# A change to a kernel

A Trainium2 kernel in raw Bass for eight cores. Each change is traced through the code before it is run; then its result is given, and at the end why.

## The inputs

From the reference program:

~~~python
kernel_name = 'mk_decoder_preln_d1_seqx_r8_0b6122'
~~~

The reference program's inputs, by name, type and shape, before any split over the cores:

~~~text
x: float32 [4, 256, 128]
ctx_1024: float32 [4, 1601, 128]
L0_attn_P_q: float32 [16, 128, 64]
L0_attn_P_k: float32 [16, 128, 64]
L0_attn_P_v: float32 [16, 128, 64]
L0_attn_P_o: float32 [16, 128, 64]
L0_xattn_Wq: float32 [128, 1024]
L0_xattn_bq: float32 [1024]
L0_xattn_Wk: float32 [128, 1024]
L0_xattn_bk: float32 [1024]
L0_xattn_Wv: float32 [128, 1024]
L0_xattn_bv: float32 [1024]
L0_xattn_Wo: float32 [1024, 128]
L0_xattn_bo: float32 [128]
L0_xattn_ln_gamma: float32 [128]
L0_xattn_ln_beta: float32 [128]
L0_ffn_w_gate: int32 [384, 128]
L0_ffn_w_up: int32 [384, 128]
L0_ffn_w_down: int32 [128, 384]
~~~

## The kernel

This version passes the check below. Parts that the changes do not touch are left out, as marked.

~~~python
from contextlib import ExitStack
import concourse.bass as bass
from concourse import mybir
ALU = mybir.AluOpType
ACT = mybir.ActivationFunctionType
AX = mybir.AxisListType
F32 = mybir.dt.float32
F32R = mybir.dt.float32r
BF16 = mybir.dt.bfloat16
I32 = mybir.dt.int32
EPS = 1e-5
MASKED = -1e30
CORES = 8
P = 128
def decoder_layer(nc, x, mask, ctx_t, ctx_k, pq, pk, pv, po, wq, bq_t, wk_t, bk_t, wv_t, bv_t, wo, bo, gamma, beta,
                  w_gate_t, w_up_t, w_down_t, out):
    SQ, D = x.shape
    SK = ctx_t.shape[1]
    HV = pv.shape[1]
    DK = 64
    H = HV // DK
    NP = H // 2
    KT = -(-SK // P)
    KL = SK - (KT - 1) * P
    FT = KT - 1
    SKP = SK + SK % 2
    BANK = 512
    CUTS = (0, BANK, 2 * BANK, 2 * BANK + (SK - 2 * BANK) // 4 * 2, SK)
    CH = len(CUTS) - 1
    HID = w_gate_t.shape[1]
    HT = HID // P
    TEMP = 1.0 / float(DK) ** 0.5
    SHARP = float(DK) ** 0.5
    GROUPS = H // 4
    with ExitStack() as ctx:
        def sb(name, shape, dt=F32):
            return ctx.enter_context(nc.sbuf_tensor(name, shape, dt))
        def pb(name, shape):
            return ctx.enter_context(nc.psum_tensor(name, shape, F32))
        def sem(name):
            return ctx.enter_context(nc.semaphore(name))
        w_pq, w_pk, w_pv = sb("w_pq", [P, HV]), sb("w_pk", [P, HV]), sb("w_pv", [P, HV])
        w_po = sb("w_po", [P, NP, D])
        w_wq = sb("w_wq", [P, HV])
        w_wk = sb("w_wk", [P, NP, D])
        w_wv = sb("w_wv", [P, NP, D])
        w_wo = sb("w_wo", [P, NP, D])
        bq_c, bk_c, bv_c = sb("bq_c", [P, NP]), sb("bk_c", [P, NP]), sb("bv_c", [P, NP])
# ... lines 49 to 52 left out
        ctx_raw = sb("ctx_raw", [P, SKP])
        keys_raw = sb("keys_raw", [P, KT, D])
        ident = sb("ident", [P, P])
# ... lines 56 to 59 left out
        bk_heads, bq_heads = sb("bk_heads", [P, NP, 2]), sb("bq_heads", [P, 2])
# ... lines 61 to 63 left out
        w_vo = sb("w_vo", [P, H, D])
        gate_w, up_w = sb("gate_w", [P, HID]), sb("up_w", [P, HID])
        down_w = sb("down_w", [P, HT, D])
        ctx_hi, ctx_lo = sb("ctx_hi", [P, SKP], F32R), sb("ctx_lo", [P, SKP], F32R)
        keys_hi, keys_lo = sb("keys_hi", [P, KT, D], F32R), sb("keys_lo", [P, KT, D], F32R)
        x_in = sb("x_in", [P, 2, D])
# ... lines 70 to 80 left out
        head_ones = sb("head_ones", [P, 2])
        qs = sb("qs", [P, NP, P])
        q_c = sb("q_c", [P, NP, P])
        qf_hi, qf_lo = sb("qf_hi", [P, H, P], F32R), sb("qf_lo", [P, H, P], F32R)
        t_bk, t_bk8 = sb("t_bk", [P, H]), sb("t_bk8", [P, H])
        mx, mx3, nb, ebias = sb("mx", [P, H, CH]), sb("mx3", [P, H]), sb("nb", [P, H]), sb("ebias", [P, H])
        spare = sb("spare", [P, 1])
        sums, sum1, rsum = sb("sums", [P, H, CH]), sb("sum1", [P, H]), sb("rsum", [P, H])
# ... lines 89 to 95 stand in the diff
        o_self_t = probs[:, 1, 0:HV].rearrange("p (c n) -> p c n", c=NP)
        ps_s = pb("ps_s", [P, 4, 512])
        ps_t = [pb("ps_t0", [P, 512]), pb("ps_t1", [P, 512])]
        ps_zy = pb("ps_zy", [P, 2, 512])
        ps_z, ps_y = ps_zy[:, 0, :], ps_zy[:, 1, :]
        x_got, mask_got = sem("x_got"), sem("mask_got")
        pq_got, pk_got, pv_got, po_got = sem("pq_got"), sem("pk_got"), sem("pv_got"), sem("po_got")
        wq_got, wk_got, wv_got, wo_got = sem("wq_got"), sem("wk_got"), sem("wv_got"), sem("wo_got")
        ctx_got, keys_got = sem("ctx_got"), sem("keys_got")
        bias_got, rows_got, ffn_got = sem("bias_got"), sem("rows_got"), sem("ffn_got")
# ... lines 106 to 112 stand in the diff
        var_done, rstd_done = sem("var_done"), sem("rstd_done")
        xn0_done, xt0_mm, warm_done, xt0_dve = sem("xn0_done"), sem("xt0_mm"), sem("warm_done"), sem("xt0_dve")
        xn_done, xt_mm, xt_cp = sem("xn_done"), sem("xt_mm"), sem("xt_cp")
        qs_mm, ks_mm, qs_done, ks_done = sem("qs_mm"), sem("ks_mm"), sem("qs_done"), sem("ks_done")
# ... lines 117 to 124 stand in the diff
        g1_done = sem("g1_done")
        t_mm, t_done = sem("t_mm"), sem("t_done")
        qf_mm, qfhi_done, qflo_done = sem("qf_mm"), sem("qfhi_done"), sem("qflo_done")
        s_mm, ebias_done, exp_done = sem("s_mm"), sem("ebias_done"), sem("exp_done")
        pt_mm, pthi_done, ptlo_done = sem("pt_mm"), sem("pthi_done"), sem("ptlo_done")
        av_mm, z_cp, zlast_cp, y_mm, y_added = (sem(n) for n in ("av_mm", "z_cp", "zlast_cp", "y_mm", "y_added"))
# ... lines 131 to 136 stand in the diff
        QF_PARTS = [(0, 0, 1), (1, 0, 1), (0, 1, 3), (1, 1, 3), (0, 4, 4), (1, 4, 4)]
        def qf_bank(part):
            return ps_t[part][:, :] if part < 2 else ps_zy[:, part % 2, :]
        def qf_part(part):
            a, p0, n = QF_PARTS[part]
            src = qf_bank(part)[:, 0:n * P].rearrange("p (c n) -> p c n", n=P)
            heads = slice(2 * p0 + a, 2 * (p0 + n - 1) + a + 1, 2)
            return src, qf_hi[:, heads, :], qf_lo[:, heads, :]
        def qf_parts_for(h):
            return max(i + 1 for i, (a, p0, n) in enumerate(QF_PARTS) if a == h % 2 and p0 <= h // 2 < p0 + n)
        def logit_bank(g):
# ... lines 148 to 155 stand in the diff
        def vo_bank(n, a):
            return (ps_s[:, a, :], ps_zy[:, a, :])[n]
        def y_last(a):
# ... lines 159 to 168 stand in the diff
        def group_tiles(g):
            return range(4 * g, min(4 * g + 4, KT))
        def tile_keys(i):
            return P if i < FT else KL
        def turned_group(u, g):
            j, a, n = u // 2, u % 2, tile_keys(4 * g)
            tiles = slice(group_tiles(g).start, group_tiles(g).stop)
# ... lines 176 to 180 left out
        def _(sp):
            def load(s, dst, src):
                sp.dma_start(dst, src).then_inc(s, 16)
            load(x_got, x_in[:, :, :], x.rearrange("(t p) d -> p t d", p=P))
# ... lines 185 to 195 stand in the diff
            load(wo_got, w_wo[:, :, :], wo.rearrange("(c p) d -> p c d", p=P))
            load(wk_got, w_wk[:, :, :], wk_t)
            load(keys_got, keys_raw[:, 0:FT, :], ctx_k[0:FT * P].rearrange("(i p) d -> p i d", p=P))
            load(keys_got, keys_raw[0:KL, FT, :], ctx_k[FT * P:SK])
            load(rows_got, bo_row[:, :], bo.partition_broadcast(P))
# ... lines 201 to 209 left out
        def _(pool):
            steps = [0]
            def then(ins):
                steps[0] += 1
                ins.then_inc(pool_step, 1)
                pool.wait_ge(pool_step, steps[0])
# ... lines 216 to 224 left out
            pool.tensor_copy(ident_b[:, :], ident[:, :]).then_inc(identb_done, 1)
# ... lines 226 to 228 left out
            pool.memset(head_ones[DK:P, 1:2], 1.0).then_inc(ones_done, 1)
            pool.wait_ge(ones_done, 1)
            then(pool.memset(bk_heads[:, :, :], 0.0))
            then(pool.memset(bq_heads[:, :], 0.0))
            pool.memset(ctx_raw[:, SK:SKP], 0.0).then_inc(pad_done, 1)
            pool.wait_ge(pad_done, 1)
            inverse_root(0, 2)
# ... lines 236 to 252 stand in the diff
                cols = slice(CUTS[k], CUTS[k + 1] if k < CH - 1 else SKP)
                pool.tensor_tensor(ctx_lo[:, cols], ctx_raw[:, cols], ctx_hi[:, cols].bitcast(F32),
                                   ALU.subtract).then_inc(ctx_split, 1)
                pool.wait_ge(ctx_split, k + 1)
            own_products(0)
            pool.wait_ge(ctxhi_done, 1)
            context_rest(0)
            context_rest(1)
# ... lines 261 to 266 stand in the diff
                pool.wait_ge(keyshi_done, k + 1)
                pool.tensor_tensor(keys_lo[0:rows, tiles, :], keys_raw[0:rows, tiles, :],
                                   keys_hi[0:rows, tiles, :].bitcast(F32), ALU.subtract).then_inc(keys_split, 1)
                pool.wait_ge(keys_split, k + 1)
            then(pool.memset(ones[:, :], 1.0))
            pool.wait_ge(wo_got, 16)
# ... lines 273 to 275 left out
            while half:
                ins = pool.tensor_tensor(bv_wo[:, 0:half, :], bv_wo[:, 0:half, :], bv_wo[:, half:2 * half, :], ALU.add)
# ... lines 278 to 281 left out
            pool.wait_ge(bv_done, 1)
            pool.wait_ge(ffn_got, 48)
            for k, (scaled, whole) in enumerate(((gate_w[:, :], gate_int[:, :]), (up_w[:, :], up_int[:, :]),
# ... lines 285 to 290 stand in the diff
        @block.tensor
        def _(pe):
            def fold_values(first, last):
                for p in range(first, last):
                    for a in range(2):
                        rows = slice(a * DK, (a + 1) * DK)
                        mm = pe.matmul(vo_bank(p // 4, a)[:, p % 4 * P:(p % 4 + 1) * P], w_wv[rows, p, :],
                                       w_wo[rows, p, :], start=True, stop=True)
                    mm.then_inc(fold_mm, 1)
# ... lines 300 to 306 left out
            def stay_warm(n, bank):
                for _k in range(n):
                    pe.matmul(bank[:, 0:P], warm[:, :], warm[:, :], start=True, stop=True)
# ... lines 310 to 319 left out
            def self_q(n):
                for p in range(4 * n, 4 * n + 4):
                    mm = pe.matmul(ps_t[n][:, (p % 4) * P:(p % 4 + 1) * P], w_pq[:, p * P:(p + 1) * P], xt0[:, 0:P],
                                   start=True, stop=True)
                mm.then_inc(qs_mm, 1)
            def self_k(n):
                for p in range(2 * n, 2 * n + 2):
                    dst, cols = ps_s[:, n, (p % 2) * SQ:(p % 2 + 1) * SQ], slice(p * P, (p + 1) * P)
                    mm = pe.matmul(dst, w_pk[:, cols], xt0[:, :], start=True, stop=True)
                mm.then_inc(ks_mm, 1)
            def logits(g):
                banks = logit_bank(g)
                for j in range(2):
                    p = 2 * g + j
                    for a in range(2):
                        rows = slice(a * DK, (a + 1) * DK)
                        mm = pe.matmul(banks[:, a, j, :], qs[rows, p, :], ks[rows, p, :], start=False, stop=(j == 1))
                        if j == 1:
                            mm.then_inc(logit_mm, 1)
            def masks(g):
                for a in range(2):
                    mask_logits(logit_bank(g)[:, a])
            def diagonal(k):
# ... lines 343 to 349 stand in the diff
                pe.wait_ge(qs_done, n + 1)
                pe.matmul(ps_t[n][:, :], xt0[:, 0:P], w_pv[:, n * BANK:(n + 1) * BANK], start=True,
                          stop=True).then_inc(vs_mm, 1)
# ... lines 353 to 413 stand in the diff
            pe.wait_ge(bk_done, 1)
            for a in range(2):
# ... lines 416 to 443 stand in the diff
                                   start=True, stop=True)
                mm.then_inc(t_mm, 1)
            def scores(u, c):
# ... lines 447 to 459 stand in the diff
                pe.wait_ge(exp_done, CH * u + chunks_for(g))
                if TG * u + g >= 2:
                    pe.wait_ge(ptlo_done, TG * u + g - 1)
                for i in group_tiles(g):
                    n = tile_keys(i)
                    mm = pe.transpose(ps_t[g % 2][0:n, (i % 4) * P:(i % 4 + 1) * P], probs[:, u % 2, i * P:i * P + n],
                                      ident[:, :])
                mm.then_inc(pt_mm, 1)
            def context_sum(j, s, z, first, last):
# ... lines 469 to 472 left out
                return pe.matmul(z, c[0:n, i, :], pt[0:n, j % 2, i, :, :].rearrange("p a n -> p (a n)"),
                                 start=first, stop=last)
            def weigh(j, first, last):
# ... lines 476 to 483 stand in the diff
                if first < last == AV_STEPS:
                    pe.wait_ge(ptlo_done, TG * (2 * j + 2))
                for s in range(first, last):
                    mm = context_sum(j, s, ps_z[:, 0:2 * P], s == 0, s == AV_STEPS - 1)
                    if s == AV_STEPS - 1:
                        mm.then_inc(av_mm, 1)
            def project(j):
                pe.wait_ge(z_cp, j + 1)
                pe.wait_ge(vo_cp, 4)
                pe.wait_ge(y_added, j + 1)
                for a in range(2):
                    mm = pe.matmul(ps_y[:, a * P:(a + 1) * P], z_sb[:, j % 2, a, :], w_vo[:, 2 * j + a, :],
                                   start=True, stop=True)
                mm.then_inc(y_mm, 1)
            AV_STEPS = 3 * KT
# ... lines 499 to 520 stand in the diff
                    if j >= 0:
                        weigh(j, AV_CUTS[4 * (u % 2) + k], AV_CUTS[4 * (u % 2) + k + 1])
# ... lines 523 to 555 stand in the diff
                    turn(u, 0)
                    some(1)
# ... lines 558 to 560 left out
                    last = NP - 1
# ... lines 562 to 571 left out
                    for s in range(3 * FT, AV_STEPS):
                        mm = context_sum(last, s, z_last, False, s == AV_STEPS - 1)
# ... lines 574 to 599 left out
        def _(act):
            def copy_vo(first, last, a):
                bank = vo_bank(first // 4, a)
# ... lines 603 to 611 left out
            def exp_self(g, i):
                act.wait_ge(nmax_done, 2 * g + i // 2 + 1)
                logit = logit_bank(g)[:, i // 2, i % 2, :]
                act.activation(logit, logit, ACT.Exp, bias=nmx[:, 4 * g + i:4 * g + i + 1],
                               accum_out=sums_s[:, 4 * g + i:4 * g + i + 1]).then_inc(es_done, 1)
            def exp_diagonal(k):
                heads = slice(k * H // 2, (k + 1) * H // 2)
                act.wait_ge(gap_done, k + 1)
                act.activation(e_diag[:, heads], gap[:, heads], ACT.Exp).then_inc(ediag_done, 1)
            act.wait_ge(xt0_mm, 2)
# ... lines 622 to 642 stand in the diff
            def cross_bias(p, src):
                act.activation(q_c[:, p, :], src, ACT.Identity, bias=bq_c[:, p:p + 1]).then_inc(qc_act, 1)
            def round_queries(part):
                act.wait_ge(qf_mm, part + 1)
                src, hi, _lo = qf_part(part)
                if part < 2:
                    act.activation(hi, src, ACT.Identity, bias=kq_bias[:, part:part + 1]).then_inc(qfhi_done, 1)
                else:
                    act.activation(hi, src, ACT.Copy).then_inc(qfhi_done, 1)
            act.wait_ge(wqk_cp, 1)
            round_queries(0)
# ... lines 654 to 665 stand in the diff
                    if u >= 2:
                        act.wait_ge(pt_mm, TG * (u - 1))
                w = chunk_width(c)
                act.activation(probs[:, u % 2, CUTS[c]:CUTS[c + 1]], ps_s[:, c, 0:w], ACT.Exp,
                               bias=ebias[:, u:u + 1], scale=TEMP,
                               accum_out=sums[:, u, c:c + 1]).then_inc(exp_done, 1)
            def round_turned(u, g):
# ... lines 673 to 676 left out
                src, hi, _lo = turned_group(u, g)
                act.activation(hi, src, ACT.Copy).then_inc(pthi_done, 1)
            def copy_z(j):
                act.wait_ge(av_mm, j + 1)
                if j >= 2:
                    act.wait_ge(y_mm, j - 1)
# ... lines 683 to 689 stand in the diff
                    round_turned(u - 1, 3)
                if u % 2 == 0 and u >= 4:
                    copy_z(u // 2 - 2)
                exps(u, 2)
                round_turned(u, 0)
# ... lines 695 to 706 stand in the diff
            act.activation(spare[:, :], spare[:, :], ACT.Silu).then_inc(spare_done, 1)
            act.wait_ge(xt2_mm, 1)
            act.activation(xt2[:, :], ps_t[0][:, 0:P], ACT.Copy).then_inc(xt2_cp, 1)
            act.wait_ge(rstd3_done, 1)
            for c in range(HT):
                act.wait_ge(gate_mm, c + 1)
                act.activation(h_gate[:, c, :], ps_s[:, c, 0:P], ACT.Silu, scale=rstd3[:, 0:1]).then_inc(gate_done, 1)
            for c in range(HT - 1):
                act.wait_ge(ht_mm, c + 1)
                act.activation(h_t[:, c, :], ps_s[:, c, 0:P], ACT.Copy).then_inc(ht_cp, 1)
        @block.vector
        def _(dve):
# ... lines 719 to 723 left out
            def then(ins):
                dve.wait_ge(dve_step, mark(ins))
# ... lines 726 to 745 left out
            def keep_k(n):
                dve.wait_ge(ks_mm, n + 1)
                dve.tensor_copy(ks[:, 2 * n:2 * n + 2, :],
                                ps_s[:, n, :].rearrange("p (c n) -> p c n", n=SQ)).then_inc(ks_done, 1)
            def maxima_self(g, a):
                dve.wait_ge(logit_mm, 2 * g + a + 1)
                cols = slice(4 * g + 2 * a, 4 * g + 2 * a + 2)
                dve.tensor_reduce(nmx[:, cols], logit_bank(g)[:, a], AX.X, ALU.max, negate=True).then_inc(nmax_done, 1)
            def diagonal_gap(k):
                heads = slice(k * H // 2, (k + 1) * H // 2)
# ... lines 756 to 762 stand in the diff
                dve.wait_ge(es_done, heads.stop)
                inverted = mark(dve.reciprocal(rsum_s[:, heads], sums_s[:, heads]))
                dve.wait_ge(ediag_done, heads.start // 8 + 1)
                dve.wait_ge(dve_step, inverted)
                then(dve.tensor_tensor(w_diag[:, heads], e_diag[:, heads], rsum_s[:, heads], ALU.mult))
            def weigh_values(heads):
                n, first = heads.stop - heads.start, heads.start % 8 * DK
                dve.wait_ge(vs_mm, heads.start // 8 + 1)
                dve.tensor_tensor(o_self[:, heads.start * DK:heads.stop * DK].rearrange("p (h k) -> p h k", k=DK),
                                  ps_t[heads.start // 8][:, first:first + n * DK].rearrange("p (h k) -> p h k", k=DK),
                                  w_diag[:, heads].unsqueeze(2).broadcast_to([P, n, DK]), ALU.mult).then_inc(os_done, 1)
            def copy_turned(n, first, last):
                dve.wait_ge(ot_mm, n)
                dve.tensor_copy(o_self_t[:, first:last, :],
# ... lines 777 to 813 stand in the diff
            rest_summed = []
            def centre_rest():
                dve.wait_ge(dve_step, rest_summed[0])
                then(dve.bn_stats(xb_stats[:, :], xb[:, :]))
# ... lines 818 to 831 left out
            def query_rest(part):
                src, hi, lo = qf_part(part)
                dve.wait_ge(qfhi_done, part + 1)
                if part < 2:
                    dve.scalar_tensor_tensor(out=lo, in0=src, scalar=kq_bias[:, part:part + 1], in1=hi.bitcast(F32),
                                             op0=ALU.add, op1=ALU.subtract).then_inc(qflo_done, 1)
                else:
                    dve.tensor_tensor(lo, src, hi.bitcast(F32), ALU.subtract).then_inc(qflo_done, 1)
            def copy_share(k, first, last, bank):
                dve.wait_ge(t_mm, k + 1)
                heads = slice(2 * first, 2 * last)
                share = bank[:, 0:2 * (last - first)]
                dve.tensor_copy(t_bk[:, heads], share)
                dve.tensor_scalar(t_bk8[:, heads], share, TEMP, None, ALU.mult).then_inc(t_done, 1)
            def maximum(u, c):
                dve.wait_ge(s_mm, CH * u + (FIRST_ORDER.index(c) if u == 0 else c) + 1)
                return dve.tensor_reduce(mx[:, u, c:c + 1], ps_s[:, c, 0:chunk_width(c)], AX.X, ALU.max)
            def first_maxima(u):
                return dve.tensor_reduce(mx3[:, u:u + 1], mx[:, u, 0:CH - 1], AX.X, ALU.max)
            def exp_bias(u):
# ... lines 852 to 862 stand in the diff
                                       ALU.add))
                dve.tensor_scalar(ebias[:, u:u + 1], nb[:, u:u + 1], -TEMP, t_bk8[:, u:u + 1], ALU.mult,
                                  ALU.add).then_inc(ebias_done, 1)
            def rest_turned(u, g):
# ... lines 867 to 870 left out
                src, hi, lo = turned_group(u, g)
                dve.tensor_tensor(lo, src, hi.bitcast(F32), ALU.subtract).then_inc(ptlo_done, 1)
            def sum_weights(j):
                dve.wait_ge(exp_done, CH * (2 * j + 2))
                heads = slice(2 * j, 2 * j + 2)
                return dve.tensor_reduce(sum1[:, heads], sums[:, heads, :], AX.X, ALU.add)
            def inverse_weights(j):
                heads = slice(2 * j, 2 * j + 2)
                return dve.reciprocal(rsum[:, heads], sum1[:, heads])
            def add_head(j, a):
                dve.wait_ge(y_mm, j + 1 if j < NP - 1 else j + 1 + a)
                return dve.scalar_tensor_tensor(out=y[:, :],
                                                in0=ps_y[:, a * P:(a + 1) * P] if j < NP - 1 else y_last(a),
                                                scalar=rsum[:, 2 * j + a:2 * j + a + 1], in1=y[:, :],
                                                op0=ALU.mult, op1=ALU.add)
            query_rest(0)
# ... lines 887 to 899 stand in the diff
                if more:
# ... lines 901 to 906 stand in the diff
                    maximum(u + 1, 1)
                rest_turned(u, 0)
                if more:
                    exp_bias(u + 1)
# ... lines 911 to 921 stand in the diff
                    centre_rest()
                if j >= 0 and u % 2 == 0:
# ... lines 924 to 978 left out
    rows = x.shape[1] // 2
# ... lines 980 to 983 left out
    heads = a["L0_attn_P_q"].shape[0]
# ... lines 985 to 1006 left out
    for core in range(CORES):
# ... lines 1008 to 1028 left out
~~~

## The check

Each version is built for the chip and then run in the instruction-level simulator with its race detector on. The run must end, and the outputs must be finite and agree with the reference within bounds. A version can fail by a data race, a semaphore race, a deadlock, NaN or inf, wrong values, a read of memory that it has not written, or a refusal by the build. The simulator fills memory that was never written with NaN and refuses most reads of bytes that still belong to an earlier tile. The race detector takes semaphore waits and drains, with what follows from them, as order. Queue order serves between TensorE's matmuls and transposes, except in the row-tile case below; on another engine it does not order a compute instruction's write after an earlier compute instruction's read, whatever the distance. It also counts as data races, when nothing orders them, two engines on one PSUM bank and 32-partition quadrant, reads included; two matmuls from different row tiles of one tiling mode into one bank and quadrant; and two Pool instructions in which different Q7 cores both read or both write the same 16 partitions, the cores being counted from each operand's start partition. A wait on an engine's compute instruction covers its earlier compute instructions. Most reads of SBUF or PSUM bytes last written under another tensor's name are refused, padding included.

## Change 1, to the kernel above

~~~diff
--- before.py
+++ after.py
@@ -89,7 +89,9 @@
         probs = sb("probs", [P, 2, SK])
         pt_hi, pt_lo = sb("pt_hi", [P, 2, KT, 2, P], F32R), sb("pt_lo", [P, 2, KT, 2, P], F32R)
         z_sb = sb("z_sb", [P, 2, 2, P])
-        h_gate, h_act, h_t = sb("h_gate", [P, HT, P]), sb("h_act", [P, HT, P]), sb("h_t", [P, HT, P])
+        h_all = sb("h_all", [P, 3, HT, P])
+        h_gate, h_act, h_t = h_all[:, 0], h_all[:, 1], h_all[:, 2]
+        qf_raw = h_all[:, :, :, :].rearrange("p k c n -> p (k c) n")
         ks = w_vo[:, :, :].rearrange("p h d -> p (h d)").rearrange("p (c n) -> p c n", n=SQ)
         qk_prod = probs[:, 1, 0:HV].rearrange("p (c n) -> p c n", c=NP)
         o_self = probs[:, 0, 0:HV]
@@ -106,7 +108,7 @@
         ident_done, identb_done = sem("ident_done"), sem("identb_done")
         mask_done = sem("mask_done")
         ones_done, pad_done, bk_done, bv_done = sem("ones_done"), sem("pad_done"), sem("bk_done"), sem("bv_done")
-        ctxhi_done, ctx_split, keyshi_done, keys_split = (sem(n) for n in ("ctxhi_done", "ctx_split", "keyshi_done",
+        ks1_done, ctxhi_done, ctx_split, keyshi_done, keys_split = (sem(n) for n in ("ks1_done", "ctxhi_done", "ctx_split", "keyshi_done",
                                                                             "keys_split"))
         ffn_scaled, spare_done = sem("ffn_scaled"), sem("spare_done")
         dve_step, pool_step = sem("dve_step"), sem("pool_step")
@@ -117,8 +119,8 @@
         xt0_act, prod_done, diag_mm = sem("xt0_act"), sem("prod_done"), sem("diag_mm")
         gap_done, ediag_done = sem("gap_done"), sem("ediag_done")
         logit_mm, nmax_done, es_done = sem("logit_mm"), sem("nmax_done"), sem("es_done")
-        vs_mm, os_done, ot_mm, ot_cp, ys_mm, x1_done = (sem(n) for n in ("vs_mm", "os_done", "ot_mm", "ot_cp", "ys_mm",
-                                                                         "x1_done"))
+        vs_mm, os_done, ot_mm, ot_cp, ys_mm, x1_done = (sem(n) for n in ("vs_mm", "os_done", "ot_mm",
+                                                                                  "ot_cp", "ys_mm", "x1_done"))
         wqt_mm, wqt_cp, wqk_mm, wqk_cp = sem("wqt_mm"), sem("wqt_cp"), sem("wqk_mm"), sem("wqk_cp")
         fold_mm, vo_cp, bo_mm, bo_done = sem("fold_mm"), sem("vo_cp"), sem("bo_mm"), sem("bo_done")
         qc_mm, qc_act, qc_dve = sem("qc_mm"), sem("qc_act"), sem("qc_dve")
@@ -131,6 +133,7 @@
         gate_mm, up_mm, gate_done, hact_done, down_mm = (sem(n) for n in ("gate_mm", "up_mm", "gate_done", "hact_done",
                                                                            "down_mm"))
         fin_done, out_put = sem("fin_done"), sem("out_put")
+        qraw_done, qpool_done, qpool_hi = sem("qraw_done"), sem("qpool_done"), sem("qpool_hi")
         x2c_done, xt2_mm, xt2_cp, ht_mm, ht_cp = (sem(n) for n in ("x2c_done", "xt2_mm", "xt2_cp", "ht_mm", "ht_cp"))
         htlast_cp, var3_done, rstd3_done = sem("htlast_cp"), sem("var3_done"), sem("rstd3_done")
         block = ctx.enter_context(nc.Block())
@@ -148,8 +151,8 @@
             banks = (ps_zy[:, :, :], ps_s[:, 0:2, :], ps_s[:, 2:4, :], ps_zy[:, :, :])[g]
             return banks.rearrange("p a (j n) -> p a j n", j=2)
         def turned(first, n=1):
-            bank = (ps_s[:, 0, :], ps_s[:, 1, :], ps_s[:, 3, :], ps_t[first % 2][:, :])[first // 2]
-            col = first % 2 * P
+            bank, col = ((ps_s[:, 0, :], first * P) if first < 4 else (ps_s[:, 1, :], (first - 4) * P) if first < 6
+                         else (ps_s[:, 3, :], (first - 6) * P))
             return bank[:, col:col + n * P]
         def up_bank(c):
             return (ps_s[:, 3, :], ps_z, ps_y)[c]
@@ -159,10 +162,10 @@
             return (ps_z, ps_s[:, 2, :])[a][:, 0:P]
         def chunk_width(c):
             return CUTS[c + 1] - CUTS[c]
-        WARM, LEAD_WARM, VALUE_WARM, TURN_WARM = 32, 6, 10, 12
-        DIAG = ps_s[:, 0, 0:H], ps_s[:, 2, 2 * P:2 * P + H]
+        WARM, LEAD_WARM = 42, 4
+        DIAG = ps_t[1][:, 0:H]
         Y_SELF = ps_s[:, 2, 0:P]
-        WQ_TURN = ps_t[1][:, 0:P]
+        WQ_TURN = ps_s[:, 3, 3 * P:4 * P]
         FIRST_ORDER = (2, 0, 1, 3)
         TAIL_WARM = 13
         TG = -(-KT // 4)
@@ -185,11 +188,11 @@
             load(pq_got, w_pq[:, :], pq)
             load(pk_got, w_pk[:, :], pk)
             load(mask_got, mask_in[:, :], mask)
+            load(ctx_got, ctx_raw[:, 0:SK], ctx_t)
             load(pv_got, w_pv[:, :], pv)
             load(bias_got, bq_c[:, :], bq_t)
             load(bias_got, bk_c[:, :], bk_t)
             load(bias_got, bv_c[:, :], bv_t)
-            load(ctx_got, ctx_raw[:, 0:SK], ctx_t)
             load(wq_got, w_wq[:, :], wq)
             load(po_got, w_po[:, :, :], po.rearrange("(c p) d -> p c d", p=P))
             load(wv_got, w_wv[:, :, :], wv_t)
@@ -236,17 +239,11 @@
             pool.wait_ge(mask_got, 16)
             pool.tensor_copy(mask_b[:, :, :], mask_in[:, :].unsqueeze(1).broadcast_to([P, 2, SQ])).then_inc(mask_done, 1)
             pool.wait_ge(mask_done, 1)
-            pool.wait_ge(bias_got, 48)
-            for a in range(2):
-                rows = slice(a * DK, (a + 1) * DK)
-                then(pool.tensor_copy(bq_heads[rows, a:a + 1], bq_c[rows, 0:1]))
-            then(pool.tensor_copy(bk_heads[0:DK, :, 0], bk_c[0:DK, :]))
-            pool.tensor_copy(bk_heads[DK:P, :, 1], bk_c[DK:P, :]).then_inc(bk_done, 1)
-            pool.wait_ge(bk_done, 1)
             def own_products(k):
                 half = slice(k * NP // 2, (k + 1) * NP // 2)
                 pool.wait_ge(qs_done, k + 1)
-                pool.wait_ge(ks_done, 2 * k + 2)
+                pool.wait_ge(ks_done, 2 * k + 1 - k)
+                pool.wait_ge(ks1_done, 1)
                 pool.tensor_tensor(qk_prod[:, half, :], qs[:, half, :], ks[:, half, 0:P], ALU.mult).then_inc(prod_done, 1)
                 pool.wait_ge(prod_done, k + 1)
             def context_rest(k):
@@ -261,6 +258,13 @@
             own_products(1)
             context_rest(2)
             context_rest(3)
+            pool.wait_ge(bias_got, 48)
+            for a in range(2):
+                rows = slice(a * DK, (a + 1) * DK)
+                then(pool.tensor_copy(bq_heads[rows, a:a + 1], bq_c[rows, 0:1]))
+            then(pool.tensor_copy(bk_heads[0:DK, :, 0], bk_c[0:DK, :]))
+            pool.tensor_copy(bk_heads[DK:P, :, 1], bk_c[DK:P, :]).then_inc(bk_done, 1)
+            pool.wait_ge(bk_done, 1)
             inverse_root(1)
             pool.wait_ge(xn_done, 1)
             for k, (rows, tiles) in enumerate(((P, slice(0, FT)), (KL, slice(FT, KT)))):
@@ -285,6 +289,13 @@
                                                  (down_w[:, :, :], down_int[:, :, :]))):
                 pool.tensor_scalar(scaled, whole, 1.0 / 127.0, None, ALU.mult).then_inc(ffn_scaled, 1)
                 pool.wait_ge(ffn_scaled, k + 1)
+            for part in range(4, len(QF_PARTS)):
+                _src, hi, lo = qf_part(part)
+                raw = qf_raw[:, 4 * (part - 4):4 * (part - 3), :]
+                pool.wait_ge(qraw_done, part - 3)
+                pool.tensor_copy(hi, raw).then_inc(qpool_hi, 1)
+                pool.wait_ge(qpool_hi, part - 3)
+                pool.tensor_tensor(lo, raw, hi.bitcast(F32), ALU.subtract).then_inc(qpool_done, 1)
             inverse_root(2)
             pool.wait_ge(var3_done, 1)
             pool.tensor_tensor(rstd3[:, :], var3[:, :], nhalf[:, 0:1], ALU.pow).then_inc(rstd3_done, 1)
@@ -343,7 +354,7 @@
                 pe.wait_ge(ones_done, 1)
                 pe.wait_ge(prod_done, k + 1)
                 for p in range(k * NP // 2, (k + 1) * NP // 2):
-                    mm = pe.matmul(DIAG[k][:, 2 * p:2 * p + 2], qk_prod[:, p, :], head_ones[:, :], start=True, stop=True)
+                    mm = pe.matmul(DIAG[:, 2 * p:2 * p + 2], qk_prod[:, p, :], head_ones[:, :], start=True, stop=True)
                 mm.then_inc(diag_mm, 1)
             def values(n):
                 pe.wait_ge(pv_got, 16)
@@ -353,61 +364,65 @@
             pe.wait_ge(pq_got, 16)
             pe.wait_ge(xt0_dve, 1)
             self_q(0)
+            self_q(1)
             pe.wait_ge(pk_got, 16)
             pe.wait_ge(xt0_act, 1)
             self_k(0)
-            self_q(1)
+            self_k(1)
             pe.wait_ge(mask_done, 1)
             masks(0)
             pe.wait_ge(qs_done, 1)
             pe.wait_ge(ks_done, 1)
             logits(0)
-            self_k(1)
             self_k(2)
-            pe.wait_ge(ks_done, 2)
+            pe.wait_ge(ks1_done, 1)
             masks(1)
             logits(1)
             self_k(3)
+            diagonal(0)
             pe.wait_ge(qs_done, 2)
-            pe.wait_ge(ks_done, 4)
+            pe.wait_ge(ks_done, 3)
             masks(2)
             logits(2)
-            values(0)
             pe.wait_ge(es_done, 4)
             masks(3)
             logits(3)
-            pe.wait_ge(wq_got, 16)
-            pe.transpose(WQ_TURN, w_wq[:, 0:P], ident[:, :]).then_inc(wqt_mm, 1)
-            pe.wait_ge(es_done, 8)
-            diagonal(0)
-            pe.wait_ge(wqt_cp, 1)
-            values(1)
-            stay_warm(VALUE_WARM, ps_s[:, 1, :])
+            values(0)
+            pe.wait_ge(gap_done, 1)
+            diagonal(1)
             def turn_self(c):
                 return pe.transpose(turned(c), o_self[:, c * P:(c + 1) * P], ident[:, :])
             def project_self(c):
                 return pe.matmul(Y_SELF, o_self_t[:, c, :], w_po[:, c, :], start=False, stop=(c == NP - 1))
-            for g in range(2):
-                pe.wait_ge(os_done, g + 1)
-                turn_self(2 * g)
-                turn_self(2 * g + 1).then_inc(ot_mm, 1)
             pe.wait_ge(es_done, 12)
-            diagonal(1)
-            pe.wait_ge(wv_got, 16)
-            pe.wait_ge(wo_got, 16)
-            pe.wait_ge(ot_cp, 2)
-            fold_values(0, 4)
+            pe.wait_ge(wq_got, 16)
+            pe.transpose(WQ_TURN, w_wq[:, 0:P], ident[:, :]).then_inc(wqt_mm, 1)
+            pe.wait_ge(os_done, 1)
+            for c in range(4):
+                mm = turn_self(c)
+            mm.then_inc(ot_mm, 1)
+            pe.wait_ge(gap_done, 2)
+            values(1)
+            pe.matmul(Y_SELF, ident[:, :], x_in[:, 0, :], start=True, stop=False)
             pe.wait_ge(po_got, 16)
-            pe.wait_ge(gap_done, 2)
-            pe.matmul(Y_SELF, ident[:, :], x_in[:, 0, :], start=True, stop=False)
-            for c in range(4):
-                project_self(c)
-            pe.wait_ge(os_done, 3)
+            pe.wait_ge(ot_cp, 1)
+            project_self(0)
+            project_self(1)
+            pe.wait_ge(os_done, 2)
             turn_self(4)
             turn_self(5).then_inc(ot_mm, 1)
-            pe.wait_ge(ot_cp, 3)
+            project_self(2)
+            pe.wait_ge(wqt_cp, 1)
+            pe.wait_ge(os_done, 3)
+            turn_self(6)
+            turn_self(7).then_inc(ot_mm, 1)
+            project_self(3)
+            pe.wait_ge(ot_cp, 2)
             project_self(4)
             project_self(5)
+            pe.wait_ge(ot_cp, 3)
+            project_self(6)
+            project_self(7).then_inc(ys_mm, 1)
             pe.wait_ge(es_done, H)
             pe.wait_ge(wqt_cp, 1)
             pe.wait_ge(wk_got, 16)
@@ -416,28 +431,25 @@
                 rows = slice(a * DK, (a + 1) * DK)
                 pe.matmul(ps_zy[:, a, 0:P], wq_turned[rows, :], w_wk[rows, 0, :], start=True, stop=True)
             pe.matmul(ps_y[:, P:P + 2], w_wk[:, 0, :], bq_heads[:, :], start=True, stop=True).then_inc(wqk_mm, 1)
-            for c in range(NP - 2, NP):
-                pe.wait_ge(os_done, c - 2)
-                turn_self(c).then_inc(ot_mm, 1)
-            for c in range(NP - 2, NP):
-                pe.wait_ge(ot_cp, c - 2)
-                mm = project_self(c)
-            mm.then_inc(ys_mm, 1)
+            pe.wait_ge(wv_got, 16)
+            pe.wait_ge(wo_got, 16)
+            fold_values(0, 4)
             pe.wait_ge(wqk_cp, 1)
-            fold_values(4, NP)
-            stay_warm(TURN_WARM, ps_t[1])
+            fold_values(4, 6)
             def cross_q(first, last, bank):
                 for p in range(first, last):
                     mm = pe.matmul(bank[:, (p - first) * P:(p - first + 1) * P], w_wq[:, p * P:(p + 1) * P], xt1[:, :],
                                    start=True, stop=True)
                 mm.then_inc(qc_mm, 1)
             def fold_queries(part):
-                a, p0, n = QF_PARTS[part]
-                rows = slice(a * DK, (a + 1) * DK)
+                _a, p0, n = QF_PARTS[part]
                 for j in range(n):
-                    mm = pe.matmul(qf_bank(part)[:, j * P:(j + 1) * P], w_wk[rows, p0 + j, :], q_c[rows, p0 + j, :],
-                                   start=True, stop=True)
-                mm.then_inc(qf_mm, 1)
+                    for a in range(2):
+                        rows = slice(a * DK, (a + 1) * DK)
+                        mm = pe.matmul(qf_bank(part + a)[:, j * P:(j + 1) * P], w_wk[rows, p0 + j, :],
+                                       q_c[rows, p0 + j, :], start=True, stop=True)
+                        if j == n - 1:
+                            mm.then_inc(qf_mm, 1)
             def bk_share(first, last, bank):
                 for p in range(first, last):
                     mm = pe.matmul(bank[:, 2 * (p - first):2 * (p - first) + 2], q_c[:, p, :], bk_heads[:, p, :],
@@ -447,13 +459,15 @@
                 last = CUTS[c + 1] if c < CH - 1 else SKP
                 keys, dst = slice(CUTS[c], last), ps_s[:, c, 0:last - CUTS[c]]
                 first = c == (FIRST_ORDER[0] if u == 0 else 0)
-                if first:
+                if first and u < 8:
                     pe.wait_ge(qfhi_done, qf_parts_for(u))
+                elif first:
+                    pe.wait_ge(qpool_done, qf_parts_for(u) - 4)
                 if u > 0:
                     pe.wait_ge(exp_done, CH * (u - 1) + c + 1)
                 pe.matmul(dst, qf_hi[:, u, :], ctx_hi[:, keys], start=True, stop=False)
                 pe.matmul(dst, qf_hi[:, u, :], ctx_lo[:, keys], start=False, stop=False)
-                if first:
+                if first and u < 8:
                     pe.wait_ge(qflo_done, qf_parts_for(u))
                 pe.matmul(dst, qf_lo[:, u, :], ctx_hi[:, keys], start=False, stop=True).then_inc(s_mm, 1)
             def turn(u, g):
@@ -476,8 +490,7 @@
                 if first == 0 < last:
                     pe.wait_ge(ptlo_done, TG * (2 * j + 2) - 1)
                     if j == 0:
-                        pe.wait_ge(qflo_done, 5)
-                        pe.wait_ge(t_done, 2)
+                        pe.wait_ge(qraw_done, 2)
                         pe.wait_ge(keys_split, 2)
                     else:
                         pe.wait_ge(z_cp, j)
@@ -499,22 +512,22 @@
             AV_CUTS = (0, 3, 6, 18, 18, 21, 25, AV_STEPS, AV_STEPS)
             pe.wait_ge(xn_done, 1)
             pe.transpose(ps_t[0][:, 0:P], xn1[:, :], ident[:, :]).then_inc(xt_mm, 1)
+            fold_values(6, NP)
             pe.wait_ge(xt_cp, 1)
             for a in range(2):
                 pe.matmul(qf_bank(a)[:, 0:P], w_qk[:, a, :], xt1[:, :], start=True, stop=True).then_inc(qf_mm, 1)
-            cross_q(0, 4, ps_s[:, CH - 1, :])
-            pe.wait_ge(ctx_split, 2)
-            for c in FIRST_ORDER:
-                if c == CH - 1:
-                    pe.wait_ge(qc_act, 4)
-                scores(0, c)
-            pe.wait_ge(qflo_done, 1)
-            bk_share(0, 4, ps_t[0][:, :])
-            pe.wait_ge(vo_cp, 4)
-            fold_queries(2)
-            fold_queries(3)
+            cross_q(0, 1, ps_s[:, CH - 1, :])
+            pe.wait_ge(ctx_split, 4)
+            scores(0, FIRST_ORDER[0])
+            scores(0, FIRST_ORDER[1])
+            pe.wait_ge(qc_act, 1)
+            bk_share(0, 1, ps_t[0][:, :])
+            scores(0, FIRST_ORDER[2])
+            scores(0, FIRST_ORDER[3])
             pe.wait_ge(qflo_done, 2)
-            cross_q(4, NP, ps_t[1][:, :])
+            cross_q(1, 4, ps_t[1][:, :])
+            pe.wait_ge(t_done, 1)
+            cross_q(4, NP, ps_t[0][:, :])
             for u in range(H):
                 j = u // 2 - 1
                 def some(k):
@@ -523,33 +536,33 @@
                 if u + 1 < H:
                     scores(u + 1, 0)
                     if u == 0:
-                        pe.wait_ge(t_done, 1)
+                        pe.wait_ge(qc_dve, 2)
                     turn(u, 0)
                     scores(u + 1, 1)
-                    if u == 0:
-                        pe.wait_ge(qc_dve, 1)
+                    if u == 2:
+                        pe.wait_ge(t_done, 3)
                     some(0)
                     turn(u, 1)
                     scores(u + 1, 2)
                     scores(u + 1, 3)
                     some(1)
                     if u == 0:
+                        pe.wait_ge(vo_cp, 4)
+                        fold_queries(2)
+                        bk_share(1, 2, ps_z[:, 3 * P:])
+                    if u == 1:
+                        pe.wait_ge(t_done, 2)
                         pe.wait_ge(qflo_done, 4)
                         fold_queries(4)
-                    if u == 1:
-                        pe.wait_ge(qflo_done, 5)
-                        bk_share(4, NP, ps_z)
                     turn(u, 2)
-                    if u == 1:
-                        pe.wait_ge(vo_cp, 4)
-                        fold_queries(5)
                     if u == 3:
-                        pe.wait_ge(qflo_done, len(QF_PARTS))
                         value_bias(ps_y[:, 0:P])
                     if u % 2 == 0 and u >= 4:
                         project(u // 2 - 2)
                     some(2)
                     turn(u, 3)
+                    if u == 1:
+                        bk_share(2, NP, ps_t[1][:, 3 * P:])
                     some(3)
                 else:
                     some(0)
@@ -622,21 +635,23 @@
             act.activation(xt0[:, P:SQ], ps_s[:, 2, 0:P], ACT.Copy).then_inc(xt0_act, 1)
             keep_q(0)
             keep_q(1)
-            for g in range(GROUPS - 1):
+            act.wait_ge(ks_mm, 2)
+            act.activation(ks[:, 2:4, :], ps_s[:, 1, :].rearrange("p (c n) -> p c n", n=SQ), ACT.Copy).then_inc(ks1_done, 1)
+            act.wait_ge(ctx_got, 16)
+            act.wait_ge(pad_done, 1)
+            act.activation(ctx_hi[:, :], ctx_raw[:, :], ACT.Copy).then_inc(ctxhi_done, 1)
+            for g in range(GROUPS):
                 for i in range(4):
                     exp_self(g, i)
-            exp_diagonal(0)
-            for i in range(2):
-                exp_self(GROUPS - 1, i)
+                if g == 1:
+                    exp_diagonal(0)
             exp_diagonal(1)
-            for i in range(2, 4):
-                exp_self(GROUPS - 1, i)
+            act.wait_ge(keys_got, 32)
+            for rows, tiles in ((P, slice(0, FT)), (KL, slice(FT, KT))):
+                act.activation(keys_hi[0:rows, tiles, :], keys_raw[0:rows, tiles, :], ACT.Copy).then_inc(keyshi_done, 1)
             act.wait_ge(wqk_mm, 1)
             act.activation(w_qk[:, :, :], ps_zy[:, :, 0:P], ACT.Copy)
             act.activation(kq_bias[:, :], ps_y[:, P:P + 2], ACT.Copy).then_inc(wqk_cp, 1)
-            act.wait_ge(keys_got, 32)
-            for rows, tiles in ((P, slice(0, FT)), (KL, slice(FT, KT))):
-                act.activation(keys_hi[0:rows, tiles, :], keys_raw[0:rows, tiles, :], ACT.Copy).then_inc(keyshi_done, 1)
             act.wait_ge(fold_mm, 4)
             copy_vo(0, 4, 0)
             copy_vo(0, 4, 1)
@@ -654,12 +669,13 @@
             round_queries(1)
             act.wait_ge(qc_mm, 1)
             act.wait_ge(bias_got, 48)
-            for p in range(4):
-                cross_bias(p, ps_s[:, CH - 1, p * P:(p + 1) * P])
+            cross_bias(0, ps_s[:, CH - 1, 0:P])
             act.wait_ge(fold_mm, NP)
             copy_vo(4, NP, 0)
             copy_vo(4, NP, 1)
-            round_queries(2)
+            def keep_raw(part):
+                act.wait_ge(qf_mm, part + 1)
+                act.activation(qf_raw[:, 4 * (part - 4):4 * (part - 3), :], qf_part(part)[0], ACT.Copy).then_inc(qraw_done, 1)
             def exps(u, c):
                 if c == 0:
                     act.wait_ge(ebias_done, u + 1)
@@ -683,7 +699,6 @@
                 act.activation(z_sb[:, j % 2, :, :], ps_z[:, 0:2 * P].rearrange("p (a n) -> p a n", a=2),
                                ACT.Copy).then_inc(z_cp, 1)
             exps(0, 0)
-            round_queries(3)
             for u in range(H):
                 exps(u, 1)
                 if u > 0:
@@ -695,12 +710,16 @@
                 exps(u, 3)
                 round_turned(u, 1)
                 if u == 0:
-                    round_queries(4)
+                    act.wait_ge(t_mm, 2)
+                    round_queries(2)
                 round_turned(u, 2)
                 if u + 1 < H:
                     exps(u + 1, 0)
+                if u == 0:
+                    round_queries(3)
                 if u == 1:
-                    round_queries(5)
+                    keep_raw(4)
+                    keep_raw(5)
             round_turned(H - 1, 3)
             copy_z(NP - 2)
             act.wait_ge(spare_done, 2)
@@ -756,7 +775,7 @@
                 dve.wait_ge(diag_mm, k + 1)
                 dve.wait_ge(nmax_done, GROUPS * (k + 1))
                 dve.tensor_tensor(gap[:, heads].rearrange("p (g a j) -> p g a j", a=2, j=2),
-                                  DIAG[k][:, heads].rearrange("p (g j a) -> p g a j", a=2, j=2),
+                                  DIAG[:, heads].rearrange("p (g j a) -> p g a j", a=2, j=2),
                                   nmx[:, heads].rearrange("p (g a j) -> p g a j", a=2, j=2),
                                   ALU.add).then_inc(gap_done, 1)
             def weights(heads):
@@ -777,37 +796,27 @@
                                 turned(first, last - first).rearrange("p (c n) -> p c n", n=P)).then_inc(ot_cp, 1)
             keep_k(0)
             maxima_self(0, 0)
-            keep_k(1)
             maxima_self(0, 1)
             keep_k(2)
             maxima_self(1, 0)
             maxima_self(1, 1)
             keep_k(3)
+            diagonal_gap(0)
             maxima_self(2, 0)
             maxima_self(2, 1)
-            dve.wait_ge(ctx_got, 16)
-            dve.wait_ge(pad_done, 1)
-            dve.tensor_copy(ctx_hi[:, :], ctx_raw[:, :]).then_inc(ctxhi_done, 1)
-            maxima_self(GROUPS - 1, 0)
-            maxima_self(GROUPS - 1, 1)
+            weights(slice(0, 8))
+            maxima_self(3, 0)
+            maxima_self(3, 1)
+            weigh_values(slice(0, 8))
+            diagonal_gap(1)
             dve.wait_ge(wqt_mm, 1)
             dve.tensor_copy(wq_turned[:, :], WQ_TURN).then_inc(wqt_cp, 1)
-            diagonal_gap(0)
-            weights(slice(0, 8))
-            weigh_values(slice(0, 4))
-            weigh_values(slice(4, 8))
-            copy_turned(1, 0, 2)
-            copy_turned(2, 2, 4)
-            diagonal_gap(1)
-            weights(slice(8, 12))
+            copy_turned(1, 0, 4)
+            weights(slice(8, H))
             weigh_values(slice(8, 12))
-            copy_turned(3, 4, 6)
-            weights(slice(12, 14))
-            weigh_values(slice(12, 14))
-            weights(slice(14, H))
-            weigh_values(slice(14, H))
-            copy_turned(4, NP - 2, NP - 1)
-            copy_turned(5, NP - 1, NP)
+            weigh_values(slice(12, H))
+            copy_turned(2, 4, 6)
+            copy_turned(3, 6, NP)
             dve.wait_ge(ys_mm, 1)
             normalise(1, [Y_SELF], [xn1[:, :]], xn_done)
             dve.tensor_copy(x1[:, :], Y_SELF).then_inc(x1_done, 1)
@@ -852,11 +861,12 @@
                 third = mark(maximum(u, CH - 2 if u > 0 else FIRST_ORDER[CH - 2]))
                 maximum(u, CH - 1)
                 dve.wait_ge(dve_step, third)
-                if u == 8:
+                if u == 2:
                     dve.wait_ge(t_done, 2)
+                if u == 4:
+                    dve.wait_ge(t_done, 3)
                 three = mark(first_maxima(u))
                 if u == 0:
-                    copy_share(0, 0, 4, ps_t[0][:, :])
                     dve.wait_ge(t_done, 1)
                 dve.wait_ge(dve_step, three)
                 then(dve.tensor_scalar(nb[:, u:u + 1], mx[:, u, CH - 1:CH], mx3[:, u:u + 1], t_bk[:, u:u + 1], ALU.max,
@@ -887,13 +897,17 @@
             query_rest(1)
             for c in FIRST_ORDER[:CH - 2]:
                 maximum(0, c)
+            copy_share(0, 0, 1, ps_t[0][:, :])
             exp_bias(0)
-            query_rest(2)
-            dve.wait_ge(qc_mm, 2)
-            dve.wait_ge(bias_got, 48)
-            dve.tensor_tensor(q_c[:, 4:NP, :], ps_t[1][:, 0:(NP - 4) * P].rearrange("p (c n) -> p c n", n=P),
-                              bq_c[:, 4:NP].unsqueeze(2).broadcast_to([P, NP - 4, P]), ALU.add).then_inc(qc_dve, 1)
-            query_rest(3)
+            def keep_queries(k, first, last, bank):
+                dve.wait_ge(qc_mm, k)
+                dve.wait_ge(bias_got, 48)
+                dve.tensor_tensor(q_c[:, first:last, :],
+                                  bank[:, 0:(last - first) * P].rearrange("p (c n) -> p c n", n=P),
+                                  bq_c[:, first:last].unsqueeze(2).broadcast_to([P, last - first, P]),
+                                  ALU.add).then_inc(qc_dve, 1)
+            keep_queries(2, 1, 4, ps_t[1])
+            keep_queries(3, 4, NP, ps_t[0])
             for u in range(H):
                 more = u + 1 < H
                 j = u // 2 - 2
@@ -901,6 +915,8 @@
                     maximum(u + 1, 0)
                 if u > 0:
                     rest_turned(u - 1, 3)
+                if u == 2:
+                    copy_share(2, 2, NP, ps_t[1][:, 3 * P:])
                 if j >= 0 and u % 2 == 0:
                     inverted = mark(inverse_weights(j))
                 if more:
@@ -911,11 +927,9 @@
                 rest_turned(u, 1)
                 rest_turned(u, 2)
                 if u == 0:
-                    query_rest(4)
-                if u == 1:
-                    copy_share(1, 4, NP, ps_z)
-                if u == 2:
-                    query_rest(5)
+                    query_rest(2)
+                    copy_share(1, 1, 2, ps_z[:, 3 * P:])
+                    query_rest(3)
                 if u == 3:
                     start_sums()
                 if u == 5:
~~~

### Trace

1. The diff, hunk by hunk.
 - `h_all` replaces three tensors; `qf_raw` views it.
 - New semaphores are `ks1_done`, `qraw_done`, `qpool_done` and `qpool_hi`.
 - `turned` moves to `ps_s` banks 0, 1 and 3, `DIAG` to `ps_t[1]`, `WQ_TURN` to `ps_s` bank 3. Warm-up counts change.
 - The `ctx_raw` load is issued earlier.
 - Pool: bias copies move later, the `own_products` waits change, and a query split for parts 4 and 5 is added.
 - PE: self attention is reordered; `fold_queries` pairs row halves; waits change in `scores` and `weigh`; `cross_q` and `bk_share` are re-cut.
 - ACT takes keys pairs 2 and 3, `ctx_hi`, and `keep_raw`.
 - DVE drops `keep_k(1)` and `ctx_hi`, and reorders maxima, gaps and weights.

2. `h_all` size. `up_bank` has three entries, so HT is 3. `[P, 3, 3, P]` takes the same bytes as the three old tensors, so nothing grows. `qf_raw` has 9 blocks; part 4 uses 0:4 and part 5 uses 4:8. In range.

3. Is `diagonal(0)` safe in `ps_t[1]`, which `self_q(1)` filled and ACT's `keep_q(1)` reads? PE issues it before `pe.wait_ge(qs_done, 2)`. It does wait `prod_done` 1, and `own_products(0)` waits `ks1_done` 1. That increment is on an ACT compute instruction issued after `keep_q(1)`, and a wait on an engine's compute instruction covers its earlier compute instructions. The read is ordered by `pool.wait_ge(ks1_done, 1)`.

4. Who writes `ks`? DVE runs `keep_k(0)`, then `keep_k(2)`, then `keep_k(3)`, each ending in `.then_inc(ks_done, 1)`. ACT writes `ks[:, 2:4, :]` and increments `ks1_done`. The values are therefore:
 - `ks_done` 1: pairs 0 and 1 written.
 - `ks_done` 2: pairs 4 and 5 also written.
 - `ks_done` 3: pairs 6 and 7 also written.
 PE's own wait before `masks(2)` is `ks_done, 3`, which agrees with this count.

5. Pool reads with `pool.wait_ge(ks_done, 2 * k + 1 - k)`. For k=0 the value is 1, and with `ks1_done` 1 it covers `half` = 0:4, pairs 0 to 3. That trip is complete.

6. For k=1 the value is 2 + 1 - 1 = 2, and `half` = 4:8, pairs 4 to 7. Of the calls that write this half, at `ks_done` 2 only `keep_k(2)` has completed, which is pairs 4 and 5. The instruction reads `ks[:, 4:8, 0:P]`, including pairs 6 and 7, which `keep_k(3)` writes under its own `ks_mm` wait.

7. Does anything else order `keep_k(3)` before `own_products(1)`? The other waits in front of it on Pool, from `own_products(0)` on, are:
 - `qs_done` 2, incremented by `keep_q(1)`, which follows PE's `self_q(1)`.
 - `ks1_done` 1, which needs `ks_mm` 2.
 - `ctxhi_done` 1, an ACT instruction behind `ctx_got`, `pad_done` and the two above.
 - `ctx_split` and `prod_done`, Pool's own increments.
 None follows from `ks_mm` 4 or from `keep_k(3)`. ACT's `exp_self` comes after `ctx_hi`, so no maximum is implied either. The old wait was `2 * k + 2` = 4 with four `keep_k` calls; the new count stops one short of three. The pair 6 and 7 write and read have no order.

8. Could that read instead meet memory that was never written? `ks` lies in `w_vo`, whose folded values come later, so an early read would meet unwritten bytes. But Pool must first pass two `context_rest` subtractions of many columns, behind the `ctx_t` load, while DVE needs only a few reductions. The write probably lands first in time, and the detector goes by waits rather than by time.

9. The remaining PSUM moves. Logits group 1 used banks 0 and 1, group 2 used banks 2 and 3. `pe.wait_ge(es_done, 12)` stands before `WQ_TURN`, the turned columns and `Y_SELF`. `turn_self(6)` writes bank 3 only after `wqt_cp` 1, so DVE's read of `WQ_TURN` is over. `values(1)` writes `ps_t[1]` after `gap_done` 2. These close.

10. Counts on DVE. `diagonal_gap(0)` needs `nmax_done` 4; four maxima precede it. `weights(slice(0, 8))` needs `es_done` 8 and `ediag_done` 1, both met after ACT's group 1. `weights(slice(8, H))` needs 16 and 2, met at the end of ACT's loop. `copy_turned` 1 to 3 match three `ot_mm` increments. No cycle appears: ACT's `exp_diagonal(0)` needs `gap_done` 1, which needs only Pool's first product and PE's `diagonal(0)`.

11. `qk_prod` and `o_self_t` share `probs[:, 1]`. `copy_turned(1, 0, 4)` waits `ot_mm` 1, issued on PE after `diagonal(1)`, so its overwrite follows the last read of the products.

12. The query hand-over. `keep_raw` copies parts 4 and 5 on ACT, and Pool reads SBUF only, as the Trainium skill's PSUM page requires of GpSimd. `scores(8, 0)` waits `qpool_done` 1 and `scores(9, 0)` waits 2, from `qf_parts_for(u) - 4`. `weigh` waits `qraw_done` 2 before overwriting `ps_z`. `bk_share(1, 2, ps_z[:, 3 * P:])` begins at column 384, past part 2's three blocks, and `act.wait_ge(t_mm, 2)` keeps ACT off that bank while PE writes it. `fold_queries` sends the two row halves to different banks, so their row tiles do not meet.

13. Weighing. The gap in step 6 exists on every schedule, since it is a missing wait rather than a timing matter, and it comes early in the kernel. A read of unwritten memory is possible only if Pool gets ahead of DVE. The forecast is a data race on `ks` pairs 6 and 7 between DVE's `keep_k(3)` and Pool's `own_products(1)`.

Verdict before the run: it fails with a data race (chance of passing: 4 in 100).

### Result

The version failed with a data race.

~~~text
RaceCondition: Single-core race (core 0)
READ(w_vo) without proper synchronization with prior op WRITE(w_vo) which is DVE instruction #17, but this READ is only synchronized with DVE instructions through #14.
Prior Instruction I-1790 : DVE TensorCopy out=[dt.float32@w_vo_set+1536:[[2048, 128], [1, 512]]] in=[dt.float32@ps_s_set+1536:[[2048, 128], [1, 512]]]  update:S[ks_done]++1
Current Instruction I-114 :  PL TensorTensor out=[dt.float32@probs_set+2113:[[3202, 128], [1, 512]]] in=[dt.float32@qs_set+512:[[1024, 128], [1, 512]], dt.float32@w_vo_set+1024:[[2048, 128], [256, 4], [1, 128]]] op=AluOpType.mult  update:S[prod_done]++1
~~~

## Trying a fix

Steps 6 and 7: I-1790, DVE #17, is `keep_k(3)`; I-114 is `own_products(1)`, covered through #14. It needs `ks_done` 3, so `2 * k + 1`. Likewise unwaited: `bk_share(2, NP, ...)` writes `ps_t[1]` beside ACT's `round_turned(1, 3)`; step 12's `t_mm` guard stops at 2.

~~~diff
--- before.py
+++ after.py
@@ -243,5 +243,5 @@
                 half = slice(k * NP // 2, (k + 1) * NP // 2)
                 pool.wait_ge(qs_done, k + 1)
-                pool.wait_ge(ks_done, 2 * k + 1 - k)
+                pool.wait_ge(ks_done, 2 * k + 1)
                 pool.wait_ge(ks1_done, 1)
                 pool.tensor_tensor(qk_prod[:, half, :], qs[:, half, :], ks[:, half, 0:P], ALU.mult).then_inc(prod_done, 1)
@@ -702,4 +702,6 @@
             for u in range(H):
                 exps(u, 1)
+                if u == 2:
+                    act.wait_ge(t_mm, 3)
                 if u > 0:
                     round_turned(u - 1, 3)
~~~

Pool now waits 1 and 3, exactly the counts that, with `ks1_done` 1, cover pairs 0 to 3 and 4 to 7; `keep_k(3)` needs nothing from the second product. The third `t_mm` comes from PE straight after `turn(1, 3)`, which ACT needs anyway, so no cycle appears. The main risk is another fault hidden behind the first, in left-out waits or the reordered PSUM banks. Chance of passing: 77 in 100.

The patched version passed the check.

The run confirms that the two hunks together pass the check; the patched version was not run on a chip. The first hunk cures the reported race and restores no old order of work. The second rests on left-out lines 673 to 676, since the wait inside `round_turned` is not printed, and no run tested it alone, so its race is unproven. It gives up any overlap of ACT's `round_turned(1, 3)` with the last bias share. All of the change's regrouping stays.

## Why change 1 failed

The rule comes from the message and the code: a read needs a wait that covers another engine's write. Before the change, `2 * k + 2` came to 4 on the last trip, and DVE's four `keep_k` calls made that the whole of `ks`.

The architecture page of the Trainium skill says engines synchronize only through semaphores and calls unsynced access to one memory a real hazard, so on a chip `own_products(1)` could read bytes of `ks` that `keep_k(3)` has not yet written and form wrong products. Pool has two context subtractions first, so a wrong result there is possible, not certain; not run.

The trace in hindsight. The forecast was right and reached the real cause. Steps 5, 6 and 7 decided it, and they hold.

Step 4 is right: its order of the `keep_k` calls and its three counts agree with the code. Step 10 overstates one thing: `gap_done` 1 does not need "only" Pool's first product and PE's `diagonal(0)`, since `diagonal_gap(0)` also waits for `nmax_done` 4, as the same step says. Those maxima do not wait for `exp_diagonal(0)`, so this adds no cycle.

Step 8's doubt, a read of unwritten memory first, is settled: the detector reported the race. Step 12 looks at the bank of the second bias share and passes over the third, which `bk_share(2, NP, ps_t[1][:, 3 * P:])` writes right after `turn(1, 3)`. The printed lines show no wait that keeps ACT's read of that bank apart from it. The failing run stopped before it could tell, and the patched version, which passed, has a wait there. Its pass keeps the moved banks of step 9 and the counts of step 10.

To carry over. When one of several producers moves to another engine with its own semaphore, recount the old semaphore's increments for every wait, and match each value to the slices its reader touches, on the last trip as well as the first.
